# Readiness signalling for the two halves of the transposed attention context, from the PSUM evacuation on two engines to the output projection

A Trainium2 kernel in raw Bass, reviewed for correctness before it was run.

## The reference

~~~python
import numpy as np
import jax
import jax.numpy as jnp
def _softmax(x, axis=-1):
    return jax.nn.softmax(x, axis=axis)
def _gelu(x):
    return jax.nn.gelu(x, approximate=True)
def _silu(x):
    return jax.nn.silu(x)
def _sigmoid(x):
    return jax.nn.sigmoid(x)
def _layernorm(x, axis=-1, eps=1e-05):
    m = jnp.mean(x, axis=axis, keepdims=True)
    v = jnp.var(x, axis=axis, keepdims=True)
    return (x - m) / jnp.sqrt(v + eps)
def _scatter_add(tgt, idx, src, axis=0):
    return tgt.at[idx].add(src)
def _segment_sum(src, seg, n):
    return jax.ops.segment_sum(src, seg, n)
kernel_name = 'mk_perceiver_d1_seqx_r4_d215ec'
def setup_inputs(seed: int=0):
    np.random.seed(seed)
    _w = jnp.asarray
    def _rec_inputs():
        import jax
        import jax.numpy as jnp
        _rk = jax.random.key(seed)
        x = -0.000125 + 0.9999 * jax.random.normal(jax.random.fold_in(_rk, 1), (2, 64, 1024), jnp.float32)
        _lenS = 64 - jax.random.randint(jax.random.fold_in(_rk, 7), (2,), 0, max(1, 64 // 4) + 1, jnp.int32)
        _lenS2 = 1024 - jax.random.randint(jax.random.fold_in(_rk, 8), (2,), 0, max(1, 1024 // 4) + 1, jnp.int32)
        _ctx_4096P = jax.random.normal(jax.random.fold_in(_rk, 11), (2, 16, 1024), jnp.float32)
        _ctx_4096c = jax.random.dirichlet(jax.random.fold_in(_rk, 511), 0.3 * jnp.ones((16,), jnp.float32), (2, 1024))
        _ctx_4096t = jnp.einsum('bsk,bkd->bsd', _ctx_4096c, _ctx_4096P)
        _ctx_4096t = _ctx_4096t * jax.lax.rsqrt(jnp.mean(jnp.square(_ctx_4096t)) + 1e-12) * 0.953939
        ctx_4096 = -5.72187e-05 + 0.999849 * (_ctx_4096t + 0.3 * jax.random.normal(jax.random.fold_in(_rk, 611), (2, 1024, 1024), jnp.float32))
        return (x, ctx_4096)
    x, ctx_4096 = _rec_inputs()
    def _L0_xattn_setup():
        import jax, jax.numpy as jnp
        import numpy as np
        QMIN = 0.0
        QMAX = 255.0
        def fake_quant(x, scale, zp):
            s = scale.reshape(())
            z = zp.reshape(())
            q = jnp.clip(jnp.round(x / s + z), QMIN, QMAX)
            return (q - z) * s
        key = jax.random.key(seed)
        k1, k2 = jax.random.split(key)
        B, M, K, N = (4, 512, 1024, 1024)
        x1 = jax.random.normal(k1, (B, M, K), dtype=jnp.float32)
        x2 = jax.random.normal(k2, (B, K, N), dtype=jnp.float32)
        x1_scale = jnp.full((1,), 8.0 / 255.0, dtype=jnp.float32)
        x1_zp = jnp.full((1,), 128.0, dtype=jnp.float32)
        x2_scale = jnp.full((1,), 8.0 / 255.0, dtype=jnp.float32)
        x2_zp = jnp.full((1,), 128.0, dtype=jnp.float32)
        return {'x1': x1, 'x2': x2, 'x1_scale': x1_scale, 'x1_zp': x1_zp, 'x2_scale': x2_scale, 'x2_zp': x2_zp}
    _L0_xattn_all = _L0_xattn_setup()
    _L0_xattn_in = {k: v for k, v in _L0_xattn_all.items() if k in ('x1_scale', 'x1_zp', 'x2_scale', 'x2_zp')}
    del _L0_xattn_all
    def _L0_attn_setup():
        import math
        import jax, jax.numpy as jnp
        import numpy as np
        B, T, E = (2, 512, 1024)
        H, HKV = (32, 8)
        DH = E // H
        G = H // HKV
        ROPE_THETA = 500000.0
        ROPE_FACTOR = 32.0
        HI_FREQ_FACTOR = 4.0
        LO_FREQ_FACTOR = 1.0
        ORIG_CTX = 2048
        def _rope_cos_sin(t_len):
            inv_freq = 1.0 / ROPE_THETA ** (jnp.arange(0, DH, 2, dtype=jnp.float32) / DH)
            wavelen = 2.0 * math.pi / inv_freq
            cut_lo = ORIG_CTX / HI_FREQ_FACTOR
            cut_hi = ORIG_CTX / LO_FREQ_FACTOR
            inv_freq = jnp.where(wavelen > cut_hi, inv_freq / ROPE_FACTOR, inv_freq)
            smooth = (ORIG_CTX / wavelen - LO_FREQ_FACTOR) / (HI_FREQ_FACTOR - LO_FREQ_FACTOR)
            smoothed = (1.0 - smooth) * inv_freq / ROPE_FACTOR + smooth * inv_freq
            is_medium = ~(wavelen < cut_hi) & ~(wavelen > cut_lo)
            inv_freq = jnp.where(is_medium, smoothed, inv_freq)
            pos = jnp.arange(t_len, dtype=jnp.float32)
            freqs = pos[:, None] * inv_freq[None, :]
            emb = jnp.concatenate([freqs, freqs], axis=-1)
            return (jnp.cos(emb), jnp.sin(emb))
        def _rotate_half(x):
            x1, x2 = jnp.split(x, 2, axis=-1)
            return jnp.concatenate([-x2, x1], axis=-1)
        key = jax.random.key(seed)
        kx, kq, kk, kv, ko = jax.random.split(key, 5)
        w = lambda k, shape: jax.random.normal(k, shape, jnp.float32) * 0.02
        return {'x': jax.random.normal(kx, (B, T, E), jnp.float32), 'Wq': w(kq, (E, E)), 'Wk': w(kk, (HKV * DH, E)), 'Wv': w(kv, (HKV * DH, E)), 'Wo': w(ko, (E, E))}
    _L0_attn_all = _L0_attn_setup()
    _L0_attn_in = {k: v for k, v in _L0_attn_all.items() if k in ('Wq', 'Wk', 'Wv', 'Wo')}
    del _L0_attn_all
    def _L0_ffn_setup():
        import jax, jax.numpy as jnp
        import numpy as np
        LORA_ALPHA = 32.0
        LORA_R = 16
        SCALING = LORA_ALPHA / LORA_R
        key = jax.random.key(seed)
        k1, k2, k3, k4, k5, k6 = jax.random.split(key, 6)
        B, S, D_IN, D_OUT = (4, 512, 1024, 1024)
        x = jax.random.normal(k1, (B, S, D_IN), dtype=jnp.float32)
        qweight = jax.random.randint(k2, (D_OUT, D_IN), -127, 128, dtype=jnp.int32).astype(jnp.int8)
        scales = jax.random.uniform(k3, (D_OUT,), dtype=jnp.float32, minval=0.5, maxval=1.5) * 0.01
        bias = jax.random.normal(k4, (D_OUT,), dtype=jnp.float32) * 0.02
        bound = 1.0 / np.sqrt(D_IN)
        lora_A = jax.random.uniform(k5, (LORA_R, D_IN), dtype=jnp.float32, minval=-bound, maxval=bound)
        lora_B = jax.random.normal(k6, (D_OUT, LORA_R), dtype=jnp.float32) * 0.01
        return {'x': x, 'qweight': qweight, 'scales': scales, 'bias': bias, 'lora_A': lora_A, 'lora_B': lora_B}
    _L0_ffn_all = _L0_ffn_setup()
    _L0_ffn_in = {k: v for k, v in _L0_ffn_all.items() if k in ('qweight', 'scales', 'bias', 'lora_A', 'lora_B')}
    del _L0_ffn_all
    return {'x': x, 'ctx_4096': ctx_4096, 'L0_xattn_x1_scale': _L0_xattn_in['x1_scale'], 'L0_xattn_x1_zp': _L0_xattn_in['x1_zp'], 'L0_xattn_x2_scale': _L0_xattn_in['x2_scale'], 'L0_xattn_x2_zp': _L0_xattn_in['x2_zp'], 'L0_attn_Wq': _L0_attn_in['Wq'], 'L0_attn_Wk': _L0_attn_in['Wk'], 'L0_attn_Wv': _L0_attn_in['Wv'], 'L0_attn_Wo': _L0_attn_in['Wo'], 'L0_ffn_qweight': _L0_ffn_in['qweight'], 'L0_ffn_scales': _L0_ffn_in['scales'], 'L0_ffn_bias': _L0_ffn_in['bias'], 'L0_ffn_lora_A': _L0_ffn_in['lora_A'], 'L0_ffn_lora_B': _L0_ffn_in['lora_B']}
def reference(x, ctx_4096, L0_xattn_x1_scale, L0_xattn_x1_zp, L0_xattn_x2_scale, L0_xattn_x2_zp, L0_attn_Wq, L0_attn_Wk, L0_attn_Wv, L0_attn_Wo, L0_ffn_qweight, L0_ffn_scales, L0_ffn_bias, L0_ffn_lora_A, L0_ffn_lora_B):
    import jax
    import jax.numpy as jnp
    def _L0_xattn_ref(x1, x2, x1_scale, x1_zp, x2_scale, x2_zp):
        import jax, jax.numpy as jnp
        import numpy as np
        QMIN = 0.0
        QMAX = 255.0
        def fake_quant(x, scale, zp):
            s = scale.reshape(())
            z = zp.reshape(())
            q = jnp.clip(jnp.round(x / s + z), QMIN, QMAX)
            return (q - z) * s
        q1 = fake_quant(x1, x1_scale, x1_zp)
        q2 = fake_quant(x2, x2_scale, x2_zp)
        return jnp.matmul(q1, q2)
    def _L0_attn_ref(x, Wq, Wk, Wv, Wo):
        import math
        import jax, jax.numpy as jnp
        import numpy as np
        B, T, E = (2, 512, 1024)
        H, HKV = (32, 8)
        DH = E // H
        G = H // HKV
        ROPE_THETA = 500000.0
        ROPE_FACTOR = 32.0
        HI_FREQ_FACTOR = 4.0
        LO_FREQ_FACTOR = 1.0
        ORIG_CTX = 2048
        def _rope_cos_sin(t_len):
            inv_freq = 1.0 / ROPE_THETA ** (jnp.arange(0, DH, 2, dtype=jnp.float32) / DH)
            wavelen = 2.0 * math.pi / inv_freq
            cut_lo = ORIG_CTX / HI_FREQ_FACTOR
            cut_hi = ORIG_CTX / LO_FREQ_FACTOR
            inv_freq = jnp.where(wavelen > cut_hi, inv_freq / ROPE_FACTOR, inv_freq)
            smooth = (ORIG_CTX / wavelen - LO_FREQ_FACTOR) / (HI_FREQ_FACTOR - LO_FREQ_FACTOR)
            smoothed = (1.0 - smooth) * inv_freq / ROPE_FACTOR + smooth * inv_freq
            is_medium = ~(wavelen < cut_hi) & ~(wavelen > cut_lo)
            inv_freq = jnp.where(is_medium, smoothed, inv_freq)
            pos = jnp.arange(t_len, dtype=jnp.float32)
            freqs = pos[:, None] * inv_freq[None, :]
            emb = jnp.concatenate([freqs, freqs], axis=-1)
            return (jnp.cos(emb), jnp.sin(emb))
        def _rotate_half(x):
            x1, x2 = jnp.split(x, 2, axis=-1)
            return jnp.concatenate([-x2, x1], axis=-1)
        b, t, _ = x.shape
        q = (x @ Wq.T).reshape(b, t, H, DH).transpose(0, 2, 1, 3)
        k = (x @ Wk.T).reshape(b, t, HKV, DH).transpose(0, 2, 1, 3)
        v = (x @ Wv.T).reshape(b, t, HKV, DH).transpose(0, 2, 1, 3)
        cos, sin = _rope_cos_sin(t)
        cos = cos.astype(x.dtype)[None, None]
        sin = sin.astype(x.dtype)[None, None]
        q = q * cos + _rotate_half(q) * sin
        k = k * cos + _rotate_half(k) * sin
        qg = q.reshape(b, HKV, G, t, DH)
        scores = jnp.einsum('bhgtd,bhkd->bhgtk', qg.astype(jnp.float32), k.astype(jnp.float32)) / math.sqrt(DH)
        causal = jnp.tril(jnp.ones((t, t), dtype=bool))
        scores = jnp.where(causal[None, None, None], scores, jnp.finfo(jnp.float32).min)
        attn = jax.nn.softmax(scores, axis=-1).astype(x.dtype)
        ctx = jnp.einsum('bhgtk,bhkd->bhgtd', attn, v)
        out = ctx.reshape(b, H, t, DH).transpose(0, 2, 1, 3).reshape(b, t, E)
        return out @ Wo.T
    def _L0_ffn_ref(x, qweight, scales, bias, lora_A, lora_B):
        import jax, jax.numpy as jnp
        import numpy as np
        LORA_ALPHA = 32.0
        LORA_R = 16
        SCALING = LORA_ALPHA / LORA_R
        w = qweight.astype(x.dtype) * scales[:, None]
        base = jnp.einsum('bsi,oi->bso', x, w) + bias
        lora = jnp.einsum('bsr,or->bso', jnp.einsum('bsi,ri->bsr', x, lora_A), lora_B)
        return base + lora * SCALING
    x = x + _L0_xattn_ref(_layernorm(x, axis=-1), ctx_4096, L0_xattn_x1_scale, L0_xattn_x1_zp, L0_xattn_x2_scale, L0_xattn_x2_zp)
    x = x + _L0_attn_ref(_layernorm(x, axis=-1), L0_attn_Wq, L0_attn_Wk, L0_attn_Wv, L0_attn_Wo)
    x = x + _L0_ffn_ref(_layernorm(x, axis=-1), L0_ffn_qweight, L0_ffn_scales, L0_ffn_bias, L0_ffn_lora_A, L0_ffn_lora_B)
    return x
_drawn_inputs = setup_inputs
def setup_inputs(seed=0):
    import zlib
    import numpy as np
    out = dict(_drawn_inputs(seed))
    spreads = {}
    factors = {'L0_attn_Wq': 8.0,
     'L0_attn_Wk': 8.0,
     'L0_attn_Wv': 8.0,
     'L0_attn_Wo': 8.0,
     'L0_ffn_bias': 64.0,
     'L0_ffn_lora_A': 8.0,
     'L0_ffn_lora_B': 8.0}
    for name, (base, spread) in spreads.items():
        noise = np.random.default_rng([zlib.crc32(name.encode()), seed]).standard_normal(out[name].shape)
        drawn = base * np.exp(spread * noise) if base else spread * noise
        out[name] = jnp.asarray(drawn.astype(out[name].dtype))
    for name, factor in factors.items():
        out[name] = (out[name] * factor).astype(out[name].dtype)
    return out
~~~

## The kernel before

This version failed with a semaphore race:

~~~text
SemaphoreRace: PE (I-648) waits for semaphore $169 cT_ready >= 1, which can be met by DVE (I-366) (incremented it to 1) and also by Activation (I-173) (incremented it to 2): on hardware the wait may pass after either.
~~~

~~~python
from contextlib import ExitStack
import concourse.bass as bass
from concourse import mybir
P = 128
B, T, E = 2, 64, 1024
KT = E // P
HALF = 512
HKV, DH = 8, 32
A, R = 2, 4
G = 4
LORA_R = 16
LORA_SCALE = 2.0
EPS = 1e-5
QSHIFT = 128.0
UNITS = B * KT
CHUNK = 2
F32 = mybir.dt.float32
BF16 = mybir.dt.bfloat16
U8 = mybir.dt.uint8
I8 = mybir.dt.int8
ALU = mybir.AluOpType
ACT = mybir.ActivationFunctionType
AX = mybir.AxisListType
C_ID, C_COS, C_SIN, C_MASK = 0, P, P + DH, P + 2 * DH
C_ALL = P + 2 * DH + T
S1, S2, Z1, Z2 = range(4)
def build(nc, x, ctx_in, params, consts, wkvT, wqT, woT, qwT, aT, bT, bias, scales, out):
    with ExitStack() as es:
        def sb(name, shape, dt):
            return es.enter_context(nc.sbuf_tensor(name, shape, dt))
        def sem(name):
            return es.enter_context(nc.semaphore(name))
        bank = [es.enter_context(nc.psum_tensor(f"bank{i}", [P, HALF], F32)) for i in range(8)]
        raw = sb("raw", [P, UNITS * E], F32)
        ctx_u8 = sb("ctx_u8", [P, UNITS, E], U8)
        ctxq = sb("ctxq", [P, UNITS * E], BF16)
        wq = sb("wq", [P, KT, E], F32)
        wkv = sb("wkv", [P, KT, HALF], F32)
        cst = sb("cst", [P, C_ALL], F32)
        par = sb("par", [P, 4], F32)
        sc = sb("sc", [P, 8], F32)
        xs = sb("xs", [P, E], F32)
        x0r = sb("x0r", [P, E], F32)
        xcor = sb("xcor", [P, E], F32)
        x1 = sb("x1", [P, E], F32)
        x2 = sb("x2", [P, E], F32)
        nrm = sb("nrm", [P, E], F32)
        nT = sb("nT", [P, KT, P], F32)
        y_u8 = sb("y_u8", [P, E], U8)
        q1 = sb("q1", [P, E], BF16)
        q1T = sb("q1T", [P, KT, B, P], BF16)
        identb = sb("identb", [P, P], BF16)
        maskb = sb("maskb", [P, G * A, T], BF16)
        stats = sb("stats", [P, 3, 2, 6], F32)
        mv = sb("mv", [P, 3, 2], F32)
        rs = sb("rs", [P, 3, 5], F32)
        rowsum = sb("rowsum", [P, 2], F32)
        warm = sb("warm", [P, 1], F32)
        kr = sb("kr", [P, A * R * DH], F32)
        v_tok = sb("v_tok", [P, A * R * DH], F32)
        v2 = sb("v2", [P, B, R * DH], F32)
        kT = sb("kT", [P, A, P], F32)
        rmax = sb("rmax", [P, R, 8], F32)
        rsum = sb("rsum", [P, R, 8], F32)
        rinv = sb("rinv", [P, R, 8], F32)
        lora = sb("lora", [32, P], F32)
        bTb = sb("bTb", [LORA_R + 1, E], F32)
        aTs = sb("aTs", [P, KT, LORA_R], F32)
        wo = raw[:, 0:8 * E].rearrange("p (k n) -> p k n", k=KT)
        late = raw[:, 8 * E:16 * E]
        qw_words = late[:, 0:2 * E].bitcast(mybir.dt.int32).rearrange("p (k n) -> p k n", k=KT)
        qw8 = late[:, 0:2 * E].bitcast(I8).rearrange("p (k n) -> p k n", k=KT)
        qwb = late[:, 2 * E:6 * E].bitcast(BF16).rearrange("p (k n) -> p k n", k=KT)
        scl = late[:, 6 * E:7 * E]
        outs = late[:, 7 * E:8 * E]
        att = ctxq[:, :].bitcast(F32)
        sS = att[:, 0:2048].rearrange("p (r c t) -> p r c t", r=R, c=8)
        eS = att[:, 2048:4096].rearrange("p (r c t) -> p r c t", r=R, c=8)
        pT = att[:, 4096:6144].rearrange("p (r i t) -> p r i t", r=R, i=G)
        qr = att[:, 6144:7168]
        rot = att[:, 7168:8192]
        tail = ctx_u8[:, :, :].rearrange("p u n -> p (u n)")
        qT = tail[:, 0:4 * E].bitcast(F32).rearrange("p (k t) -> p k t", k=KT)
        cT = tail[:, 4 * E:8 * E].bitcast(F32).rearrange("p (k t) -> p k t", k=KT)
        n_hi, n_mid, n_lo = (tail[:, (8 + 2 * j) * E:(10 + 2 * j) * E].bitcast(BF16)
                             .rearrange("p (k t) -> p k t", k=KT) for j in range(3))
        n_res = qT
        ident = cst[:, C_ID:C_ID + P]
        cos = cst[:, C_COS:C_COS + DH]
        sin = cst[:, C_SIN:C_SIN + DH]
        XT = [bank[0], bank[1]]
        XA = [[bank[2], bank[3]], [bank[4], bank[5]]]
        KV, QP = bank[6], [bank[7], bank[2]]
        KTP, QTP = bank[3], [bank[0], bank[1]]
        SCO = [bank[4], bank[5], bank[6], bank[3]]
        PTP = [bank[0], bank[1], bank[7], bank[2]]
        CTP = [bank[4], bank[5]]
        WOP = [bank[6], bank[3]]
        FFP = [bank[7], bank[2]]
        LDP = bank[4]
        LUP = [bank[5], bank[6]]
        s_par, s_cst, s_x = sem("s_par"), sem("s_cst"), sem("s_x")
        NCH = UNITS // CHUNK
        s_ctx = [sem(f"s_ctx{c}") for c in range(NCH)]
        s_wkv = [sem(f"s_wkv{c}") for c in range(2)]
        s_wq = [sem(f"s_wq{c}") for c in range(4)]
        s_wo = [sem(f"s_wo{c}") for c in range(4)]
        s_qw, s_scl, s_aT, s_bT, s_bias = (sem(n) for n in ("s_qw", "s_scl", "s_aT", "s_bT", "s_bias"))
        s_vdup, s_out = sem("s_vdup"), sem("s_out")
        s_warm = sem("warm_ready")
        s_sc = sem("scalars_step")
        s_idb = sem("bf16_constants_ready")
        s_ones = sem("ones_ready")
        s_lora1 = sem("lora_ones_ready")
        s_bn = sem("bn_stats_done")
        s_mv = sem("mean_var_ready")
        s_sd = sem("deviation_ready")
        s_nw = sem("newton_step")
        s_n = sem("normed_ready")
        s_y = sem("q1_rounded")
        s_q1 = sem("q1_ready")
        s_row = sem("rowconst_step")
        s_x0r = sem("x0r_ready")
        s_q1t = sem("q1_transposed")
        s_q1T = sem("q1T_ready")
        s_u8 = sem("ctx_rounded")
        s_cq = sem("ctxq_ready")
        s_xa = sem("cross_done")
        s_cor = sem("xcor_ready")
        s_x1a = sem("x1_partial")
        s_x1 = sem("x1_ready")
        s_nt = sem("norm_transposed")
        s_nT = sem("nT_ready")
        s_kv = sem("kv_done")
        s_v = sem("v_ready")
        s_kq = sem("rotation_products")
        s_rk = sem("rotated")
        s_q = sem("q_done")
        s_tt = sem("kq_transposed")
        s_T = sem("kqT_ready")
        s_s = sem("scores_done")
        s_max = sem("rowmax_ready")
        s_sub = sem("scores_shifted")
        s_exp = sem("exp_ready")
        s_sum = sem("rowsum_ready")
        s_inv = sem("rowinv_ready")
        s_p = sem("probs_ready")
        s_pt = sem("probs_transposed")
        s_pT = sem("pT_ready")
        s_c = sem("context_done")
        s_cT = sem("cT_ready")
        s_o = sem("wo_done")
        s_x2 = sem("x2_ready")
        s_qwb = sem("qwb_ready")
        s_hi, s_res, s_mid, s_lo = (sem(n) for n in ("n_hi_ready", "n_res_ready", "n_mid_ready", "n_lo_ready"))
        s_ld, s_ldc, s_lu = sem("lora_down_done"), sem("lora_ready"), sem("lora_up_done")
        s_xl, s_ff, s_t, s_fin = sem("x2_plus_lora"), sem("ffn_done"), sem("scaled_ready"), sem("final_ready")
        block = es.enter_context(nc.Block())
        def unit(u):
            c, j = divmod(u, CHUNK)
            return c % B, (c // B) * CHUNK + j
        @block.sync
        def _(sp):
            sp.dma_start(xs[:, :], x).then_inc(s_x, 16)
            for c in range(NCH):
                b, k = unit(c * CHUNK)
                src = ctx_in[b].rearrange("(k p) n -> p k n", p=P)[:, k:k + CHUNK, :]
                dst = raw[:, c * CHUNK * E:(c + 1) * CHUNK * E].rearrange("p (k n) -> p k n", k=CHUNK)
                sp.dma_start(dst, src).then_inc(s_ctx[c], 16)
            wkv_v = wkvT.rearrange("(k p) n -> p k n", p=P)
            for c in range(2):
                sp.dma_start(wkv[:, 4 * c:4 * c + 4, :], wkv_v[:, 4 * c:4 * c + 4, :]).then_inc(s_wkv[c], 16)
            wq_v = wqT.rearrange("(k p) n -> p k n", p=P)
            for c in range(4):
                h, kk = divmod(c, 2)
                ks, ns = slice(4 * kk, 4 * kk + 4), slice(h * HALF, (h + 1) * HALF)
                sp.dma_start(wq[:, ks, ns], wq_v[:, ks, ns]).then_inc(s_wq[c], 16)
            wo_v = woT.rearrange("(k p) n -> p k n", p=P)
            sp.wait_ge(s_u8, 8)
            for c in range(4):
                sp.dma_start(wo[:, 2 * c:2 * c + 2, :], wo_v[:, 2 * c:2 * c + 2, :]).then_inc(s_wo[c], 16)
            sp.wait_ge(s_u8, UNITS)
            sp.dma_start(qw_words, qwT.rearrange("(k p) n -> p k n", p=P)).then_inc(s_qw, 16)
            sp.dma_start(scl, scales.partition_broadcast(P)).then_inc(s_scl, 16)
            sp.dma_start(bTb[0:LORA_R, :], bT).then_inc(s_bT, 16)
            sp.dma_start(bTb[LORA_R:LORA_R + 1, :], bias).then_inc(s_bias, 16)
            sp.dma_start(aTs[:, :, :], aT.rearrange("(k p) n -> p k n", p=P)).then_inc(s_aT, 16)
            for h in range(2):
                sp.wait_ge(s_fin, h + 1)
                sp.dma_start(out[:, h * HALF:(h + 1) * HALF], outs[:, h * HALF:(h + 1) * HALF]).then_inc(s_out, 16)
            sp.wait_ge(s_out, 32)
        @block.scalar
        def _(act):
            act.dma_start(par[:, :], params).then_inc(s_par, 16)
            act.dma_start(cst[:, :], consts).then_inc(s_cst, 16)
            def deviation(i):
                act.wait_ge(s_mv, 2 * i + 2)
                nc.scalar.activation(rs[:, i, 1:2], rs[:, i, 0:1], ACT.Sqrt).then_inc(s_sd, 1)
            act.wait_ge(s_warm, 1)
            nc.scalar.activation(warm[:, :], warm[:, :], ACT.Sqrt).then_inc(s_warm, 1)
            deviation(0)
            act.wait_ge(s_y, 1)
            nc.scalar.activation(q1[:, :], y_u8[:, :], ACT.Copy, bias=-QSHIFT,
                                 accum_out=rowsum[:, 0:1]).then_inc(s_q1, 1)
            act.wait_ge(s_ones, 1)
            act.wait_ge(s_q1t, 1)
            q1p = XT[0][:, :].bitcast(BF16).rearrange("p (k b t) -> p k b t", k=KT, b=B)
            for b in range(B):
                nc.scalar.activation(q1T[:, :, b, b * T:(b + 1) * T], q1p[:, :, b, :], ACT.Copy).then_inc(s_q1T, 1)
            for u in range(UNITS):
                act.wait_ge(s_u8, u + 1)
                nc.scalar.activation(ctxq[:, u * E:(u + 1) * E], ctx_u8[:, u, :], ACT.Copy,
                                     bias=-QSHIFT).then_inc(s_cq, 1)
            act.wait_ge(s_xa, 1)
            for h in range(2):
                cols = slice(h * HALF, (h + 1) * HALF)
                for b in range(B):
                    mine = slice(b * T, (b + 1) * T)
                    other = slice((1 - b) * T, (2 - b) * T)
                    nc.scalar.activation(xcor[mine, cols], XA[b][h][other, :], ACT.Copy,
                                         scale=sc[mine, 5:6]).then_inc(s_cor, 1)
            deviation(1)
            nc.scalar.activation(warm[:, :], warm[:, :], ACT.Exp).then_inc(s_warm, 1)
            def take_nT(i, h):
                act.wait_ge(s_nt, 2 * (i - 1) + h + 1)
                nc.scalar.activation(nT[:, 4 * h:4 * h + 4, :], XT[h][:, :], ACT.Copy).then_inc(s_nT, 1)
            take_nT(1, 0)
            take_nT(1, 1)
            act.wait_ge(s_kv, 1)
            act.wait_ge(s_kq, 1)
            nc.scalar.activation(v_tok[:, :], KV[:, 256:512], ACT.Copy).then_inc(s_v, 1)
            act.wait_ge(s_v, 1)
            for b in range(B):
                for a in range(A):
                    act.dma_start(v2[a * T:(a + 1) * T, b, :],
                                  v_tok[b * T:(b + 1) * T, a * P:(a + 1) * P]).then_inc(s_vdup, 16)
            act.wait_ge(s_tt, 1)
            nc.scalar.activation(kT[:, :, :], KTP[:, 0:256], ACT.Copy).then_inc(s_T, 1)
            for h in range(2):
                act.wait_ge(s_tt, h + 2)
                nc.scalar.activation(qT[:, 4 * h:4 * h + 4, :], QTP[h][:, :], ACT.Copy).then_inc(s_T, 1)
            for r in range(R):
                act.wait_ge(s_sub, r + 1)
                nc.scalar.activation(eS[:, r], sS[:, r], ACT.Exp, scale=float(DH) ** -0.5).then_inc(s_exp, 1)
                if r >= 1:
                    act.wait_ge(s_pt, r)
                    nc.scalar.activation(pT[:, r - 1], PTP[r - 1][:, :], ACT.Copy).then_inc(s_pT, 1)
            act.wait_ge(s_pt, R)
            nc.scalar.activation(pT[:, R - 1], PTP[R - 1][:, :], ACT.Copy).then_inc(s_pT, 1)
            nc.scalar.activation(warm[:, :], warm[:, :], ACT.Sqrt).then_inc(s_warm, 1)
            act.wait_ge(s_c, 1)
            nc.scalar.activation(cT[:, 0:4, :], CTP[0][:, :], ACT.Copy).then_inc(s_cT, 1)
            deviation(2)
            for h in range(2):
                ks = slice(4 * h, 4 * h + 4)
                act.wait_ge(s_nt, 2 + h + 1)
                nc.scalar.activation(n_hi[:, ks, :], XT[h][:, :], ACT.Copy).then_inc(s_hi, 1)
            for h in range(2):
                ks = slice(4 * h, 4 * h + 4)
                act.wait_ge(s_res, h + 1)
                nc.scalar.activation(n_mid[:, ks, :], n_res[:, ks, :], ACT.Copy).then_inc(s_mid, 1)
            take_nT(2, 0)
            take_nT(2, 1)
            act.wait_ge(s_lora1, 1)
            act.wait_ge(s_ld, 1)
            nc.scalar.activation(lora[0:LORA_R, :], LDP[0:LORA_R, 0:P], ACT.Copy, scale=LORA_SCALE).then_inc(s_ldc, 1)
        @block.gpsimd
        def _(pool):
            nc.gpsimd.memset(q1T[:, :, 0, T:P], 1.0)
            nc.gpsimd.memset(q1T[:, :, 1, 0:T], 1.0).then_inc(s_ones, 1)
            nc.gpsimd.memset(lora[:, :], 1.0).then_inc(s_lora1, 1)
            pool.wait_ge(s_row, 2)
            nc.gpsimd.tensor_scalar(x0r[:, :], xs[:, :], rowsum[:, 1:2], 0.0, ALU.add, ALU.add).then_inc(s_x0r, 1)
            pool.wait_ge(s_qw, 16)
            for k in range(KT):
                nc.gpsimd.tensor_copy(qwb[:, k, :], qw8[:, k, :]).then_inc(s_qwb, 1)
        @block.vector
        def _(dve):
            nc.vector.memset(warm[:, :], 1.0).then_inc(s_warm, 1)
            dve.wait_ge(s_par, 16)
            nc.vector.reciprocal(sc[:, 0:2], par[:, S1:S2 + 1])
            nc.vector.tensor_tensor(sc[:, 2:3], par[:, S1:S1 + 1], par[:, S2:S2 + 1], ALU.mult)
            nc.vector.tensor_scalar(sc[:, 3:5], par[:, Z1:Z2 + 1], -QSHIFT, None, ALU.add).then_inc(s_sc, 1)
            dve.wait_ge(s_sc, 1)
            nc.vector.tensor_scalar(sc[:, 5:7], sc[:, 3:5], sc[:, 2:3], -1.0, ALU.mult, ALU.mult).then_inc(s_sc, 1)
            dve.wait_ge(s_sc, 2)
            nc.vector.tensor_scalar(sc[:, 7:8], sc[:, 6:7], sc[:, 3:4], -float(E), ALU.mult, ALU.mult).then_inc(s_sc, 1)
            dve.wait_ge(s_cst, 16)
            nc.vector.tensor_copy(identb[:, :], ident)
            nc.vector.tensor_copy(maskb[:, :, :], cst[:, C_MASK:C_MASK + T].unsqueeze(1).to_broadcast([P, 8, T]))\
                .then_inc(s_idb, 1)
            def stats_half(i, src, h):
                nc.vector.bn_stats(stats[:, i, h, :], src[:, h * HALF:(h + 1) * HALF]).then_inc(s_bn, 1)
            def recip_root(i):
                dve.wait_ge(s_bn, 2 * i + 2)
                nc.vector.bn_aggr(mv[:, i, :], stats[:, i].rearrange("p a b -> p (a b)")).then_inc(s_mv, 1)
                dve.wait_ge(s_mv, 2 * i + 1)
                nc.vector.tensor_scalar(rs[:, i, 0:1], mv[:, i, 1:2], EPS, None, ALU.add).then_inc(s_mv, 1)
                dve.wait_ge(s_sd, i + 1)
                nc.vector.reciprocal(rs[:, i, 2:3], rs[:, i, 1:2]).then_inc(s_nw, 1)
                dve.wait_ge(s_nw, 4 * i + 1)
                nc.vector.scalar_tensor_tensor(out=rs[:, i, 3:4], in0=rs[:, i, 2:3], scalar=rs[:, i, 0:1],
                                               in1=rs[:, i, 2:3], op0=ALU.mult, op1=ALU.mult).then_inc(s_nw, 1)
                dve.wait_ge(s_nw, 4 * i + 2)
                nc.vector.tensor_scalar(rs[:, i, 3:4], rs[:, i, 3:4], -0.5, 1.5, ALU.mult, ALU.add).then_inc(s_nw, 1)
                dve.wait_ge(s_nw, 4 * i + 3)
                nc.vector.tensor_tensor(rs[:, i, 4:5], rs[:, i, 3:4], rs[:, i, 2:3], ALU.mult).then_inc(s_nw, 1)
                dve.wait_ge(s_nw, 4 * i + 4)
            def normed(i, src, cols):
                nc.vector.tensor_scalar(nrm[:, cols], src[:, cols], mv[:, i, 0:1], rs[:, i, 4:5],
                                        ALU.subtract, ALU.mult).then_inc(s_n, 1)
            dve.wait_ge(s_x, 16)
            stats_half(0, xs, 0)
            stats_half(0, xs, 1)
            recip_root(0)
            normed(0, xs, slice(0, E))
            dve.wait_ge(s_sc, 3)
            dve.wait_ge(s_n, 1)
            nc.vector.tensor_scalar(y_u8[:, :], nrm[:, :], sc[:, 0:1], par[:, Z1:Z1 + 1],
                                    ALU.mult, ALU.add).then_inc(s_y, 1)
            for u in range(UNITS):
                dve.wait_ge(s_ctx[u // CHUNK], 16)
                nc.vector.tensor_scalar(ctx_u8[:, u, :], raw[:, u * E:(u + 1) * E], sc[:, 1:2], par[:, Z2:Z2 + 1],
                                        ALU.mult, ALU.add).then_inc(s_u8, 1)
                if u == 4:
                    dve.wait_ge(s_q1, 1)
                    nc.vector.tensor_scalar(rowsum[:, 1:2], rowsum[:, 0:1], sc[:, 6:7], sc[:, 7:8],
                                            ALU.mult, ALU.add).then_inc(s_row, 2)
            dve.wait_ge(s_xa, 1)
            dve.wait_ge(s_x0r, 1)
            for h in range(2):
                cols = slice(h * HALF, (h + 1) * HALF)
                for b in range(B):
                    mine = slice(b * T, (b + 1) * T)
                    nc.vector.scalar_tensor_tensor(out=x1[mine, cols], in0=XA[b][h][mine, :], scalar=sc[mine, 2:3],
                                                   in1=x0r[mine, cols], op0=ALU.mult, op1=ALU.add).then_inc(s_x1a, 1)
            for h in range(2):
                cols = slice(h * HALF, (h + 1) * HALF)
                dve.wait_ge(s_x1a, 2 * h + 2)
                dve.wait_ge(s_cor, 2 * h + 2)
                nc.vector.tensor_tensor(x1[:, cols], x1[:, cols], xcor[:, cols], ALU.add).then_inc(s_x1, 1)
            for h in range(2):
                dve.wait_ge(s_x1, h + 1)
                stats_half(1, x1, h)
            recip_root(1)
            normed(1, x1, slice(0, HALF))
            normed(1, x1, slice(HALF, E))
            def rotate(n, src, dst, tmp, heads):
                s4 = src.rearrange("p (h d) -> p h d", d=DH)
                d3 = dst.rearrange("p (h d) -> p h d", d=DH)
                t3 = tmp.rearrange("p (h d) -> p h d", d=DH)
                hd = DH // 2
                nc.vector.tensor_tensor(d3, s4, cos.unsqueeze(1).to_broadcast([P, heads, DH]), ALU.mult)
                nc.vector.tensor_tensor(t3[:, :, 0:hd], s4[:, :, hd:DH],
                                        sin[:, 0:hd].unsqueeze(1).to_broadcast([P, heads, hd]), ALU.mult)
                nc.vector.tensor_tensor(t3[:, :, hd:DH], s4[:, :, 0:hd],
                                        sin[:, hd:DH].unsqueeze(1).to_broadcast([P, heads, hd]),
                                        ALU.mult).then_inc(s_kq, 1)
                dve.wait_ge(s_kq, n + 1)
                nc.vector.tensor_tensor(dst, dst, tmp, ALU.add).then_inc(s_rk, 1)
            dve.wait_ge(s_kv, 1)
            rotate(0, KV[:, 0:256], kr[:, :], rot[:, 0:256], 8)
            for h in range(2):
                cols = slice(h * HALF, (h + 1) * HALF)
                dve.wait_ge(s_q, h + 1)
                if h == 0:
                    dve.wait_ge(s_rk, 1)
                rotate(h + 1, QP[h][:, :], qr[:, cols], rot[:, cols], 16)
            def shifted(r):
                dve.wait_ge(s_s, r + 1)
                s3 = SCO[r][:, :].rearrange("p (c t) -> p c t", t=T)
                nc.vector.tensor_reduce(rmax[:, r, :], s3, AX.X, ALU.max).then_inc(s_max, 1)
                dve.wait_ge(s_max, r + 1)
                nc.vector.tensor_tensor(sS[:, r], s3, rmax[:, r, :].unsqueeze(2).to_broadcast([P, 8, T]),
                                        ALU.subtract).then_inc(s_sub, 1)
            def probs(r):
                dve.wait_ge(s_exp, r + 1)
                nc.vector.tensor_reduce(rsum[:, r, :], eS[:, r], AX.X, ALU.add).then_inc(s_sum, 1)
                dve.wait_ge(s_sum, r + 1)
                nc.vector.reciprocal(rinv[:, r, :], rsum[:, r, :]).then_inc(s_inv, 1)
                dve.wait_ge(s_inv, r + 1)
                nc.vector.tensor_tensor(eS[:, r], eS[:, r], rinv[:, r, :].unsqueeze(2).to_broadcast([P, 8, T]),
                                        ALU.mult).then_inc(s_p, 1)
            for r in range(R):
                shifted(r)
                if r >= 1:
                    probs(r - 1)
            probs(R - 1)
            dve.wait_ge(s_c, 2)
            nc.vector.tensor_copy(cT[:, 4:8, :], CTP[1][:, :]).then_inc(s_cT, 1)
            for h in range(2):
                cols = slice(h * HALF, (h + 1) * HALF)
                dve.wait_ge(s_o, h + 1)
                nc.vector.tensor_tensor(x2[:, cols], WOP[h][:, :], x1[:, cols], ALU.add).then_inc(s_x2, 1)
                dve.wait_ge(s_x2, h + 1)
                stats_half(2, x2, h)
            recip_root(2)
            normed(2, x2, slice(0, HALF))
            normed(2, x2, slice(HALF, E))
            for h in range(2):
                ks = slice(4 * h, 4 * h + 4)
                dve.wait_ge(s_hi, h + 1)
                nc.vector.tensor_tensor(n_res[:, ks, :], XT[h][:, :].rearrange("p (k t) -> p k t", k=4),
                                        n_hi[:, ks, :], ALU.subtract).then_inc(s_res, 1)
            for h in range(2):
                ks = slice(4 * h, 4 * h + 4)
                dve.wait_ge(s_mid, h + 1)
                nc.vector.tensor_tensor(n_lo[:, ks, :], n_res[:, ks, :], n_mid[:, ks, :],
                                        ALU.subtract).then_inc(s_lo, 1)
            for h in range(2):
                cols = slice(h * HALF, (h + 1) * HALF)
                dve.wait_ge(s_lu, h + 1)
                nc.vector.tensor_tensor(x2[:, cols], LUP[h][:, :], x2[:, cols], ALU.add).then_inc(s_xl, 1)
            dve.wait_ge(s_scl, 16)
            for h in range(2):
                cols = slice(h * HALF, (h + 1) * HALF)
                dve.wait_ge(s_ff, h + 1)
                nc.vector.tensor_tensor(outs[:, cols], FFP[h][:, :], scl[:, cols], ALU.mult).then_inc(s_t, 1)
                dve.wait_ge(s_t, h + 1)
                dve.wait_ge(s_xl, h + 1)
                nc.vector.tensor_tensor(outs[:, cols], outs[:, cols], x2[:, cols], ALU.add).then_inc(s_fin, 1)
        @block.tensor
        def _(pe):
            pe.wait_ge(s_idb, 1)
            pe.wait_ge(s_q1, 1)
            q1p = XT[0][:, :].bitcast(BF16)
            for k in range(KT):
                last = nc.tensor.transpose(q1p[:, k * P:(k + 1) * P], q1[:, k * P:(k + 1) * P], identb[:, :])
            last.then_inc(s_q1t, 1)
            pe.wait_ge(s_q1T, 2)
            for u in range(UNITS):
                b, k = unit(u)
                pe.wait_ge(s_cq, u + 1)
                for h in range(2):
                    last = nc.tensor.matmul(XA[b][h][:, :], q1T[:, k, b, :],
                                            ctxq[:, u * E + h * HALF:u * E + (h + 1) * HALF],
                                            start=(k == 0), stop=(k == KT - 1))
            last.then_inc(s_xa, 1)
            def transpose_norm(i):
                for h in range(2):
                    pe.wait_ge(s_n, 1 + 2 * (i - 1) + h + 1)
                    if h == 0:
                        pe.wait_ge(s_cst, 16)
                    for j in range(4):
                        k = 4 * h + j
                        last = nc.tensor.transpose(XT[h][:, j * P:(j + 1) * P], nrm[:, k * P:(k + 1) * P], ident)
                    last.then_inc(s_nt, 1)
            transpose_norm(1)
            for k in range(KT):
                if k % 4 == 0:
                    pe.wait_ge(s_nT, k // 4 + 1)
                    pe.wait_ge(s_wkv[k // 4], 16)
                last = nc.tensor.matmul(KV[:, :], nT[:, k, :], wkv[:, k, :], start=(k == 0), stop=(k == KT - 1))
            last.then_inc(s_kv, 1)
            def queries(h):
                for k in range(KT):
                    if k % 4 == 0:
                        pe.wait_ge(s_wq[2 * h + k // 4], 16)
                    last = nc.tensor.matmul(QP[h][:, :], nT[:, k, :], wq[:, k, h * HALF:(h + 1) * HALF],
                                            start=(k == 0), stop=(k == KT - 1))
                last.then_inc(s_q, 1)
            queries(0)
            pe.wait_ge(s_rk, 1)
            for a in range(A):
                last = nc.tensor.transpose(KTP[:, a * P:(a + 1) * P], kr[:, a * P:(a + 1) * P], ident)
            last.then_inc(s_tt, 1)
            queries(1)
            def transpose_queries(h):
                pe.wait_ge(s_rk, h + 2)
                for j in range(4):
                    last = nc.tensor.transpose(QTP[h][:, j * P:(j + 1) * P],
                                               qr[:, (4 * h + j) * P:(4 * h + j + 1) * P], ident)
                last.then_inc(s_tt, 1)
            transpose_queries(0)
            for r in range(R):
                if r == 2:
                    pe.wait_ge(s_v, 1)
                if r == 3:
                    pe.wait_ge(s_T, 1)
                nc.tensor.matmul(SCO[r][:, :], identb[:, :], maskb[:, :, :].rearrange("p c t -> p (c t)"),
                                 start=True, stop=False, skip_group_check=True)
            transpose_queries(1)
            for r in range(R):
                rows = slice(r * DH, (r + 1) * DH)
                pe.wait_ge(s_T, 3)
                for a in range(A):
                    for i in range(G):
                        for b in range(B):
                            toks = slice(b * T, (b + 1) * T)
                            c = 2 * i + a
                            last = nc.tensor.matmul(SCO[r][toks, c * T:(c + 1) * T], qT[rows, 4 * a + i, toks],
                                                    kT[rows, a, toks], start=False, stop=True,
                                                    skip_group_check=True)
                last.then_inc(s_s, 1)
            def transpose_probs(r):
                pe.wait_ge(s_p, r + 1)
                e2 = eS[:, r].rearrange("p (i a) t -> p i (a t)", a=A)
                for i in range(G):
                    last = nc.tensor.transpose(PTP[r][:, i * P:(i + 1) * P], e2[:, i, :], ident)
                last.then_inc(s_pt, 1)
            def context(r):
                pe.wait_ge(s_pT, r + 1)
                if r == 0:
                    pe.wait_ge(s_vdup, 16 * A * B)
                    pe.wait_ge(s_sub, 2)
                for a in range(A):
                    for b in range(B):
                        rows = slice(a * T, (a + 1) * T)
                        dst = CTP[a][r * DH:(r + 1) * DH, :].rearrange("p (i t) -> p i t", i=G)
                        last = nc.tensor.matmul(dst[:, :, b * T:(b + 1) * T], v2[rows, b, r * DH:(r + 1) * DH],
                                                pT[rows, r, :, b * T:(b + 1) * T],
                                                start=(b == 0), stop=True, skip_group_check=True)
                    if r == R - 1:
                        last.then_inc(s_c, 1)
            for r in range(R):
                transpose_probs(r)
                if r >= 1:
                    context(r - 1)
            context(R - 1)
            pe.wait_ge(s_sub, R)
            for h in range(2):
                for k in range(KT):
                    if h == 0 and k % 4 == 0:
                        pe.wait_ge(s_cT, k // 4 + 1)
                    if h == 0 and k % 2 == 0:
                        pe.wait_ge(s_wo[k // 2], 16)
                    last = nc.tensor.matmul(WOP[h][:, :], cT[:, k, :], wo[:, k, h * HALF:(h + 1) * HALF],
                                            start=(k == 0), stop=(k == KT - 1))
                last.then_inc(s_o, 1)
            transpose_norm(2)
            def part(n, src, ready):
                for h in range(2):
                    for k in range(KT):
                        if h == 0 and k % 4 == 0:
                            pe.wait_ge(ready, k // 4 + 1)
                        if n == 0 and h == 0:
                            pe.wait_ge(s_qwb, k + 1)
                        last = nc.tensor.matmul(FFP[h][:, :], src[:, k, :], qwb[:, k, h * HALF:(h + 1) * HALF],
                                                start=(n == 0 and k == 0), stop=(n == 2 and k == KT - 1),
                                                skip_group_check=True)
                    if n == 2:
                        last.then_inc(s_ff, 1)
            part(0, n_hi, s_hi)
            part(1, n_mid, s_mid)
            pe.wait_ge(s_aT, 16)
            for k in range(KT):
                if k % 4 == 0:
                    pe.wait_ge(s_nT, 2 + k // 4 + 1)
                last = nc.tensor.matmul(LDP[0:LORA_R, 0:P], aTs[:, k, :], nT[:, k, :],
                                        start=(k == 0), stop=(k == KT - 1))
            last.then_inc(s_ld, 1)
            pe.wait_ge(s_bT, 16)
            pe.wait_ge(s_bias, 16)
            pe.wait_ge(s_ldc, 1)
            for h in range(2):
                nc.tensor.matmul(LUP[h][:, :], lora[0:LORA_R + 1, :], bTb[:, h * HALF:(h + 1) * HALF],
                                 start=True, stop=True).then_inc(s_lu, 1)
            part(2, n_lo, s_lo)
def _rope_tables(np):
    f = np.float32
    inv = (f(1.0) / f(500000.0) ** (np.arange(0, DH, 2, dtype=f) / f(DH))).astype(f)
    wavelen = f(2.0 * np.pi) / inv
    ctx_len, hi, lo, factor = 2048, 4.0, 1.0, 32.0
    base = np.where(wavelen > ctx_len / lo, inv / f(factor), inv).astype(f)
    smooth = (f(ctx_len) / wavelen - f(lo)) / f(hi - lo)
    smoothed = (f(1.0) - smooth) * base / f(factor) + smooth * base
    medium = ~(wavelen < ctx_len / hi) & ~(wavelen > ctx_len / lo)
    inv = np.where(medium, smoothed, base).astype(f)
    ang = np.arange(T, dtype=f)[:, None] * inv[None, :]
    c, s = np.cos(ang).astype(f), np.sin(ang).astype(f)
    return np.concatenate([c, c], 1), np.concatenate([-s, s], 1)
def kernel(**inputs):
    import numpy as _np
    import concourse.bacc as _bacc
    from concourse import mybir as _mybir
    from concourse.bass_utils import run_bass_kernel_spmd as _run
    f = _np.float32
    cos, sin = _rope_tables(_np)
    mask = _np.where(_np.tril(_np.ones((T, T), bool)), f(0), f(-1e30)).astype(f)
    consts = _np.concatenate([_np.eye(P, dtype=f)] + [_np.tile(t, (B, 1)) for t in (cos, sin, mask)], 1)
    def rows(n):
        return _np.asarray(inputs[n])
    params = _np.stack([_np.broadcast_to(rows("L0_xattn_" + n).reshape(1), (P,))
                        for n in ("x1_scale", "x2_scale", "x1_zp", "x2_zp")], 1)
    perm = _np.arange(E).reshape(A, R, G, DH).transpose(0, 2, 1, 3).reshape(-1)
    arrays = {
        "x": rows("x").reshape(P, E),
        "ctx": rows("ctx_4096"),
        "params": params,
        "consts": consts,
        "wkvT": _np.concatenate([rows("L0_attn_Wk"), rows("L0_attn_Wv")], 0).T,
        "wqT": rows("L0_attn_Wq")[perm].T,
        "woT": rows("L0_attn_Wo").T[perm],
        "qwT": _np.ascontiguousarray(rows("L0_ffn_qweight").T).view(_np.int32),
        "aT": rows("L0_ffn_lora_A").T,
        "bT": rows("L0_ffn_lora_B").T,
        "bias": rows("L0_ffn_bias").reshape(1, E),
        "scales": rows("L0_ffn_scales").reshape(E),
    }
    arrays = {k + "_dram": _np.ascontiguousarray(v) for k, v in arrays.items()}
    nc = _bacc.Bacc("TRN2", target_bir_lowering=False, num_devices=1)
    args = [nc.dram_tensor(k, v.shape, _mybir.dt.from_np(v.dtype), kind="ExternalInput").ap()
            for k, v in arrays.items()]
    out = nc.dram_tensor("out_dram", (P, E), F32, kind="ExternalOutput").ap()
    build(nc, *args, out)
    r = _run(nc, [arrays], core_ids=[0])
    return r.results[0]["out_dram"].reshape(B, T, E)
~~~

## The change

The transposed attention context is copied out of PSUM in two halves, one by the Activation engine and one by the Vector engine, so the copies overlap. Each half now has its own semaphore. The output projection waits for the first half before contraction blocks 0 to 3 and for the second before blocks 4 to 7, whichever copy finishes first. The rest of the fused cross-attention, attention and quantised-FFN kernel stays as it was.

~~~diff
--- before.py
+++ after.py
@@ -147,9 +147,9 @@
         s_p = sem("probs_ready")
         s_pt = sem("probs_transposed")
         s_pT = sem("pT_ready")
         s_c = sem("context_done")
-        s_cT = sem("cT_ready")
+        s_cT = [sem("cT0_ready"), sem("cT1_ready")]
         s_o = sem("wo_done")
         s_x2 = sem("x2_ready")
         s_qwb = sem("qwb_ready")
         s_hi, s_res, s_mid, s_lo = (sem(n) for n in ("n_hi_ready", "n_res_ready", "n_mid_ready", "n_lo_ready"))
@@ -248,9 +248,9 @@
             act.wait_ge(s_pt, R)
             nc.scalar.activation(pT[:, R - 1], PTP[R - 1][:, :], ACT.Copy).then_inc(s_pT, 1)
             nc.scalar.activation(warm[:, :], warm[:, :], ACT.Sqrt).then_inc(s_warm, 1)
             act.wait_ge(s_c, 1)
-            nc.scalar.activation(cT[:, 0:4, :], CTP[0][:, :], ACT.Copy).then_inc(s_cT, 1)
+            nc.scalar.activation(cT[:, 0:4, :], CTP[0][:, :], ACT.Copy).then_inc(s_cT[0], 1)
             deviation(2)
             for h in range(2):
                 ks = slice(4 * h, 4 * h + 4)
                 act.wait_ge(s_nt, 2 + h + 1)
@@ -386,9 +386,9 @@
                 if r >= 1:
                     probs(r - 1)
             probs(R - 1)
             dve.wait_ge(s_c, 2)
-            nc.vector.tensor_copy(cT[:, 4:8, :], CTP[1][:, :]).then_inc(s_cT, 1)
+            nc.vector.tensor_copy(cT[:, 4:8, :], CTP[1][:, :]).then_inc(s_cT[1], 1)
             for h in range(2):
                 cols = slice(h * HALF, (h + 1) * HALF)
                 dve.wait_ge(s_o, h + 1)
                 nc.vector.tensor_tensor(x2[:, cols], WOP[h][:, :], x1[:, cols], ALU.add).then_inc(s_x2, 1)
@@ -520,9 +520,9 @@
             pe.wait_ge(s_sub, R)
             for h in range(2):
                 for k in range(KT):
                     if h == 0 and k % 4 == 0:
-                        pe.wait_ge(s_cT, k // 4 + 1)
+                        pe.wait_ge(s_cT[k // 4], 1)
                     if h == 0 and k % 2 == 0:
                         pe.wait_ge(s_wo[k // 2], 16)
                     last = nc.tensor.matmul(WOP[h][:, :], cT[:, k, :], wo[:, k, h * HALF:(h + 1) * HALF],
                                             start=(k == 0), stop=(k == KT - 1))
~~~

## The check

The check is the build for the chip, then a run in the instruction-level simulator with its race detector on. The run must end, and the outputs must be finite and agree with the reference within bounds. The ways it can end:

A. it passes
B. a data race: two accesses to the same memory (SBUF, PSUM or DRAM) that nothing orders, a PSUM bank conflict among them
C. a semaphore race: a wait that different increments can meet, or an increment or clear that is not ordered with a wait and can change what the wait sees
D. deadlock or hang: instructions wait on each other for ever, whether the build finds the cycle, the simulator stops, or the run times out
E. NaN or inf turns up in an output or on the way
F. wrong values: finite, but they differ from the reference by more than the check allows
G. a read of memory that was never written or still holds another tile's data, or an access out of bounds
H. the build refuses the kernel: no space, an operand or instruction that the hardware rules do not allow, or a check of the builder such as low-precision accumulation
I. the chip stops the program with an error

## The review, before the run

**The changed semaphores.** `cT[:, 0:4, :]` is written once by Activation and raises `s_cT[0]` to 1. `cT[:, 4:8, :]` is written once by Vector and raises `s_cT[1]` to 1. Tensor executes `pe.wait_ge(s_cT[k // 4], 1)` at k=0 and k=4 of h=0, so each wait has exactly one possible incrementer. The h=1 pass follows in program order. No old use of `s_cT` remains. One more semaphore brings the list to about 85, from 84.

**Other semaphores.** The remaining waits were checked for mixed producers.
- `s_warm` is raised by Vector and later by Activation, but its only wait (>= 1) precedes all of Activation's increments.
- `s_vdup` (4 × 16) and `s_out` (2 × 16) are waited only at their full totals, 64 and 32.
- Every other counter has one incrementing engine or one DMA.
- `s_nt` reaches 1, 2 in the first norm and 3, 4 in the last; the waits `2 + h + 1` and `2 * (i - 1) + h + 1` match.
- `s_n` is 1, then 2/3, then 4/5. `s_mv` ends at 6, `s_nw` at 12, and `s_nT` at 4 against `2 + k // 4 + 1`.

**PSUM reuse after the projection.**
- `WOP` is banks 6 and 3, last read as scores; `pe.wait_ge(s_sub, R)` covers both.
- `XT` and `FFP` are banks 0, 1, 7 and 2, last read as `PTP`; `context(3)` has waited for `s_pT` = 4.
- `LDP` is bank 4 and `LUP[0]` is bank 5; the two new waits still give Tensor proof that both `CTP` copies finished.
- `LUP[1]` is bank 6; the `s_n` waits of `transpose_norm(2)` follow Vector's read of `WOP[0]`.

**Bank conflicts.** While Activation reads bank 4 for `cT`, Tensor may still write bank 5; Vector touches bank 5 only after `s_c` = 2. The delicate stretch is `XT`, which Activation reads twice and Vector once. Vector reads `XT[h]` after `s_hi` h+1. Activation returns to `XT` in `take_nT(2, 0)` only after `s_res` = 2, so both Vector reads have ended.

**Reused SBUF.**
- `cT`, `n_hi`, `n_mid`, `n_lo` and `n_res` lie over `ctx_u8`. Tensor saw all 16 `s_cq` increments, and every later writer follows Tensor.
- `n_res` replaces `qT` only after `s_hi`, which follows the score matmuls through `s_nt`.
- `wo` waits for `s_u8` 8 and the late region for 16; Pool fills `qwb` only after `s_qw`.
- `nT` is rewritten after `s_nt` = 3, when its earlier matmuls are done.

**Deadlock.** The tail runs `s_c`, both copies, `s_o`, `s_mv`, `s_sd`, `s_n`, `s_nt`, `s_hi`, `s_res`, `s_mid`, `s_nT`, `s_ld`, `s_ldc`, `s_lu`, `s_lo`, `s_ff`, `s_fin`. No engine waits on something that it or a successor must produce later.

**Layout.** `perm` orders columns as (a, i, r, d), matching `qT` block 4a+i, partition r*32+d, and the rows of `woT`. In `context`, `start=(b == 0)` clears only the quadrant of r. The b=1 half then overwrites clear bits, as the Trainium skill's "PSUM — Partial Sum Buffer" page describes. `lora` row 16 stays 1 from the memset and picks up the bias row of `bTb`.

**Uninitialised reads.** `q1T` has its ones halves, `v2` all four blocks, and the `CTP` banks all 128 partitions and 512 columns.

**Numerics.** int8 weights are exact in bf16, and the three-way split of the norm keeps about 24 bits. The zero-point algebra in `sc[:, 5:8]` is right, and one Newton step repairs the square root.

**Least trusted.** The `y_u8` and `ctx_u8` conversions rely on round-and-saturate writes. They also multiply by a reciprocal where the reference divides. A few quantum flips of 8/255 may occur, each about 1e-3 of a row's scale. Scores with a spread near 26 amplify that, but only in isolated rows. Nothing in the code shows the bound being exceeded.

Chances: A 0.83, B 0.04, C 0.03, D 0.01, E 0.01, F 0.06, G 0.01, H 0.01, I 0.00.

Forecast: A.

## The result

The version gave wrong values.

~~~text
output 0 (2, 64, 1024): relative error 7.277e-02 (under 2e-2 is asked for); farthest at (1, 47, 941): -7.599202632904053 for 23.74264144897461
~~~

## The repair

A later version passed the same check. Against the failing version:

~~~diff
--- before.py
+++ after.py
@@ -561,10 +561,11 @@
     inv = (f(1.0) / f(500000.0) ** (np.arange(0, DH, 2, dtype=f) / f(DH))).astype(f)
     wavelen = f(2.0 * np.pi) / inv
     ctx_len, hi, lo, factor = 2048, 4.0, 1.0, 32.0
-    base = np.where(wavelen > ctx_len / lo, inv / f(factor), inv).astype(f)
+    cut_lo, cut_hi = ctx_len / hi, ctx_len / lo
+    base = np.where(wavelen > cut_hi, inv / f(factor), inv).astype(f)
     smooth = (f(ctx_len) / wavelen - f(lo)) / f(hi - lo)
     smoothed = (f(1.0) - smooth) * base / f(factor) + smooth * base
-    medium = ~(wavelen < ctx_len / hi) & ~(wavelen > ctx_len / lo)
+    medium = ~(wavelen < cut_hi) & ~(wavelen > cut_lo)
     inv = np.where(medium, smoothed, base).astype(f)
     ang = np.arange(T, dtype=f)[:, None] * inv[None, :]
     c, s = np.cos(ang).astype(f), np.sin(ang).astype(f)
~~~

## Why

**The fault.** It lies in the host-side function `_rope_tables`, in the line `medium = ~(wavelen < ctx_len / hi) & ~(wavelen > ctx_len / lo)`. With `ctx_len, hi, lo, factor = 2048, 4.0, 1.0, 32.0` the two cuts are 512 and 2048. The kernel therefore marks every wavelength from 512 to 2048 as medium.

The reference uses the same cuts, `cut_lo` = 2048/4 = 512 and `cut_hi` = 2048/1 = 2048, but combines them the other way round: `is_medium = ~(wavelen < cut_hi) & ~(wavelen > cut_lo)`. That asks for a wavelength of at least 2048 and at most 512, which no value meets. In the reference the smoothed frequencies are never used.

**Which frequencies differ.** `DH` = 32 gives 16 frequencies, 500000^(-j/16), with wavelengths 2π·500000^(j/16). From j = 4 on they are about 167, 379, 862, 1956 and 4443. Only j = 6 and j = 7 fall between 512 and 2048.

- j = 6: `smooth` is (2048/862 − 1)/3 ≈ 0.46. The kernel uses about 0.476 of the reference's frequency 0.00729.
- j = 7: `smooth` is about 0.016. The kernel uses about 0.046 of the reference's frequency 0.00321.

Below j = 6 both keep the frequency. From j = 8 on both divide it by 32.

**From the table to the output.** A score depends on the angle difference between query and key positions. At a distance of 47 tokens the two pairs are off by about 0.18 and 0.14 rad; at 63, by about 0.24 and 0.19 rad.

The query and key weights have standard deviation 0.02 × 8 = 0.16, so after a layernorm over 1024 features each q or k element has a spread near 5.1. One rotation pair then contributes a spread near 6.5 to the scaled score. Errors of 0.18 and 0.14 rad move such a score by roughly 1 to 1.5, and at distance 63 by about 2. The softmax exponentiates that, so rows whose leading scores lie close together shift weight between values. The 8-times-scaled `Wv` and `Wo` carry the shift to the output.

The result is finite, wrong numbers: 7.277e-02 where under 2e-2 is asked for. The farthest point is at token 47, a row with long distances available, which fits.

**The repair.** The line that cures it is `medium = ~(wavelen < cut_hi) & ~(wavelen > cut_lo)`. It makes the mask empty, as in the reference, so `np.where(medium, smoothed, base)` returns `base`. The values of `smooth` and `smoothed` are still computed but no longer reach the tables. The new line for `cut_lo, cut_hi` only names the cuts, and the changed `base` line means what it meant before. This is a cure with respect to the reference, and nothing else changed in the version that passed.

The per-half `cT` semaphores have nothing to do with these values. They dealt with the earlier semaphore race, which this run no longer reports.

**Not settled.** How much of the remaining error, now under the bound, comes from quantum flips in `y_u8` and `ctx_u8` is not shown. The passing run's error is not printed. The score shifts above are estimates from input spreads, not measured.

## On a chip

Yes. The wrong cosines and sines are computed on the host and loaded through `consts`, so a chip would rotate q and k by the same wrong angles and return the same kind of wrong output with no error raised. This rests on the code; no chip run is shown.

## The review in hindsight

The review never mentions `_rope_tables`. Its numerics paragraph covers the int8 weights, the three-way split, the zero-point algebra and the Newton step, and the review then concludes: "Nothing in the code shows the bound being exceeded." That sentence assumed, unchecked, that the host-built tables equal the reference's.

Setting the kernel's `medium` line beside the reference's `is_medium` line would have shown that the cuts are exchanged. Putting in 512 and 2048 shows the reference's mask to be empty and the kernel's to catch two of the sixteen frequencies.

The review had the amplifier in hand: "Scores with a spread near 26 amplify that". It applied this to rare quantisation flips and named those conversions as least trusted. A table error that reaches every row after token 0 of each batch through two rotation pairs is, at long distances, a far larger input to the same amplifier.

Its account of the changed semaphores and of the other orderings is not contradicted: no race was reported and the run ended. F was given 0.06.

## What to carry to other kernels

When a kernel builds tables on the host, compare each line with the reference's line and evaluate the masks with the actual constants. A condition in the reference that looks odd, or can never hold, must be reproduced in its effect, because the check compares against the reference and not against the usual formula. When a version failed earlier on a race, its values have not been shown right, so the unchanged numeric code needs the same reading as the changed lines.
